# A change to a kernel

A Trainium2 kernel in raw Bass for eight cores. Each change is traced through the code before it is run; then its result is given, and at the end why.

## The inputs

The reference program's inputs, by name, type and shape, before any split over the cores:

~~~text
L0_attn_x: float32 [4, 2048, 2048]
L0_attn_wq: float32 [2048, 2048]
L0_attn_bq: float32 [2048]
L0_attn_wk: float32 [2048, 2048]
L0_attn_bk: float32 [2048]
L0_attn_wv: float32 [2048, 2048]
L0_attn_bv: float32 [2048]
L0_attn_gq: float32 [2048]
L0_attn_gk: float32 [2048]
L0_attn_w_mix: float32 [1, 5]
L0_attn_wo: float32 [2048, 2048]
L0_attn_bo: float32 [2048]
L0_ffn_w1: float32 [5632, 2048]
L0_ffn_w2: float32 [5632, 2048]
L0_ffn_w3: float32 [2048, 5632]
~~~

## The kernel

This version passes the check below. Parts that the changes do not touch are left out, as marked.

~~~python
import math
import numpy as np
import ml_dtypes
import concourse.bass as bass
import concourse.mybir as mybir
from concourse.bass_utils import run_bass_kernel_spmd
from contextlib import ExitStack
F32 = mybir.dt.float32
BF16 = mybir.dt.bfloat16
AX = mybir.AxisListType
ALU = mybir.AluOpType
ACT = mybir.ActivationFunctionType
L = 2048
DM = 2048
H = 16
HD = 128
HID = 5632
MYT = 1024
SCALE = float(HD) ** (-0.5)
EPS_RMS = 1e-6
EPS_LN = 1e-5
EPS_FFN = 1e-8
CH_SHIFTS = [0, 1, 2, 4, 8]
def compute_seq_shifts(num_shifts, max_len=2048):
# ... lines 25 to 30 left out
    else:
        positive = sorted(set((max(1, round(math.exp(math.log(max_s) * i / (half - 1)))) for i in range(half))))
        while len(positive) < half:
            new_vals = []
            for i in range(len(positive) - 1):
                mid = (positive[i] + positive[i + 1]) // 2
                if mid not in positive and mid not in new_vals:
                    new_vals.append(mid)
                if len(positive) + len(new_vals) >= half:
                    break
            if not new_vals:
                v = positive[-1] + 1
                while len(positive) + len(new_vals) < half and v <= max_s:
                    new_vals.append(v)
                    v += 1
# ... lines 46 to 51 left out
SEQ_SHIFTS = compute_seq_shifts(16, 2048)
NS = len(SEQ_SHIFTS)
DUP = 48
NW = DUP + 256
NST = 4
RW = 22
PARTS = [(0, 1), (2, 3)]
def key_groups():
    use = {}
    for si, s in enumerate(SEQ_SHIFTS):
        for t in range(8):
            use.setdefault(((t - s) // 8, (t - s) % 8), []).append((si, t))
    out = []
    for o in sorted({o for o, _ in use}):
# ... lines 66 to 75 left out
GROUPS = key_groups()
NG = len(GROUPS)
OFFS = sorted({g[0] for g in GROUPS})
def row_of(o):
    r = DUP + (o if o >= -DUP else o + 256)
    assert 0 <= r and r + 128 <= NW
    return r
STRIPS = ([("K", st, tuple(range(16)), 1) for st in range(4)]
# ... lines 84 to 89 left out
NSTRIP = len(STRIPS)
CB = [0]
for _s in STRIPS:
    CB.append(CB[-1] + len(_s[2]))
NU = 8 * NSTRIP
NQ0 = 160
NL0 = NU - 32
LASTP = len(PARTS) - 1
US_MM = 0.216
def unit(u):
    return STRIPS[u // 8] + (u % 8,)
S_OF = {(s[0], s[1], s[3]): i for i, s in enumerate(STRIPS)}
DV_N, AC_N, SQ_N = {}, {}, {}
# ... lines 103 to 110 left out
NKQ = len(SQ_N)
# ... lines 112 to 122 left out
            at = u0 - 7 + tb if tb <= 5 else u0 + tb - 6
            for q in range(4):
                per.setdefault(at, []).append(("X", half, tb, q))
    for S in range(1, NSTRIP):
        fu = 8 * S
        for i in range(len(STRIPS[S][2])):
            if S <= 20:
                at = fu - 7 + i if i < 6 else fu - 1
            else:
                at = fu - 8 + i
            per.setdefault(at, []).append(("W", S, i))
    out = []
    for at in sorted(per):
        for pc in per[at]:
            out.append(pc + (at,) if pc[0] == "X" else pc + (0, at))
    return out
FEED = feed_table()
NF = len(FEED)
W_IDX = {(p[1], p[2]): k for k, p in enumerate(FEED) if p[0] == "W"}
X_IDX = {}
for _k, _p in enumerate(FEED):
    if _p[0] == "X":
        X_IDX.setdefault((_p[1], _p[2], _p[3]), []).append(_k)
C_SC = 1.1
C_AV = 1.1
PAIRS = [(gi, bi, si, t) for gi, g in enumerate(GROUPS) for bi, prs in enumerate(g[2]) for (si, t) in prs]
NP = len(PAIRS)
GP = [0]
for _g in GROUPS:
    GP.append(GP[-1] + sum(len(x) for x in _g[2]))
RUNS = []
GR = [0]
for _gi, _g in enumerate(GROUPS):
    for _si in range(NS):
        _bt = [(bi, t) for bi, prs in enumerate(_g[2]) for (si, t) in prs if si == _si]
        for _i in range(0, len(_bt), 2):
            _b = _bt[_i:_i + 2]
            assert all(x[1] - x[0] == _b[0][1] - _b[0][0] for x in _b)
            assert len(_b) == 1 or _b[1][0] == _b[0][0] + 1
            RUNS.append((_gi, _b[0][0], _si, _b[0][1], len(_b)))
    GR.append(len(RUNS))
NR = len(RUNS)
assert sum(r[4] for r in RUNS) == NP
BG = ([("sc", st, i, C_SC * RUNS[i][4] + 0.3) for st in range(4) for i in range(NR)]
      + [("rmix", 0, 0, 6.0)]
      + [("sma", st, 0, 3.0) for st in range(4)] + [("smb", st, 0, 2.5) for st in range(4)]
      + [("av", st, i, C_AV) for st in range(4) for i in range(NP)])
S_SSQ = 8 * (S_OF[("Q", 3, 0)] + 1) + 1
def make_plan():
    slots = []
    pos = 0
    debt = 0.0
    nu = 0
    trq = []
    tr_slot = {}
    prev_cost = 0.0
    need = [[(st, tb) for st in PARTS[p] for tb in range(8)] for p in range(len(PARTS))]
    while nu < NU:
        v = len(slots)
        u = None
        if nu < NQ0:
            u = nu
        else:
            p = (nu - NQ0) // 32
            if all(k in tr_slot for k in need[p]):
                u = nu
        tr = []
        done_bg = pos >= len(BG)
        while trq and v >= NQ0 - 8 + trq[0][1] and len(tr) < ((8 if done_bg else 2) if u is None else 1):
            tr.append(trq.pop(0))
        for k in tr:
            tr_slot[k] = v
        if u is None:
            T = 4.0
            nf = 0
        else:
            T = len(STRIPS[u // 8][2]) * 3 * US_MM
            nf = sum(1 for f in FEED if f[4] == u)
        avail = T - prev_cost - 0.8 * nf + debt
        a = pos
        while pos < len(BG) and avail > 0:
            kind, st, i, c = BG[pos]
            if kind == "sc" and v < 8 * S_OF[("Q", st, 0)] + 9:
                break
            if kind == "rmix" and v < S_SSQ + 8:
                break
            if kind == "av" and (v < 137 + 8 * st or (st >= 2 and (st - 2, 7) not in tr_slot)
                                 or (st >= 2 and tr_slot[(st - 2, 7)] >= v)):
                break
            avail -= c
            pos += 1
            if kind == "av" and i == NP - 1:
                trq += [(st, tb) for tb in range(8)]
        debt = min(avail, 0.0)
        slots.append({"u": u, "bg": (a, pos), "tr": tr})
        prev_cost = 0.8 * len(tr)
        if u is not None:
            k = STRIPS[u // 8][0]
            prev_cost += {"K": 0.9, "Q": 6.0, "V": 0.0}.get(k, 2.4 if u >= NL0 else 0.0)
            nu += 1
    assert pos == len(BG) and not trq
    return slots
PLAN = make_plan()
NSLOT = len(PLAN)
SLOT_OF = {s["u"]: v for v, s in enumerate(PLAN) if s["u"] is not None}
SM_SLOT = {}
for _v, _s in enumerate(PLAN):
    for _i in range(*_s["bg"]):
        if BG[_i][0] == "sma":
            SM_SLOT[BG[_i][1]] = _v
TR_N = {}
for _s in PLAN:
    for _k in _s["tr"]:
        TR_N[_k] = len(TR_N)
NTR0 = len(TR_N)
GT = 528
GAM = {}
_g = 0
for _v in range(2, NSLOT - 34):
    for _i in range(0 if PLAN[_v]["u"] is not None and _v < 160 and _v % 8 == 7 else 3):
        if _g < GT:
            GAM.setdefault(_v, []).append(_g)
            _g += 1
assert _g == GT
S_GAM = max(max(GAM), SM_SLOT[3]) + 1
TR_BEFORE = sum(len(_s["tr"]) for _s in PLAN[:S_GAM])
FW = [(w, 0, h) for w in (0, 1) for h in (0, 1)]
for _c in range(44):
    if _c + 1 < 44:
        FW += [(w, _c + 1, h) for w in (0, 1) for h in (0, 1)]
    if _c >= 1:
        FW += [(2, _c - 1, h) for h in (0, 1)]
FW += [(2, 43, h) for h in (0, 1)]
FW_N = {f: i for i, f in enumerate(FW)}
GC = 4
def ap(t, off, dims, p0=0, np_=128):
    a = t.ap()
    return bass.AP(tensor=a.tensor, offset=a.offset + p0 * a.ap[0][0] + off,
                   ap=[[a.ap[0][0], np_]] + [list(d) for d in dims])
def dap(t_ap, off, dims):
    return bass.AP(tensor=t_ap.tensor, offset=off, ap=[list(d) for d in dims])
def build_nc(debug=False):
    nc = bass.Bass("TRN2", target_bir_lowering=False)
    ins = {}
    for nm, shp in [
        ("xT", [2, 8, 128, 2048]), ("xn", [8, 128, 2048]),
        ("wq", [4, 16, 128, 512]), ("wk", [4, 16, 128, 512]), ("wv", [4, 16, 128, 512]),
        ("wo", [4, 16, 128, 512]),
        ("bq", [DM]), ("bk", [DM]), ("bv", [DM]), ("bo", [DM]), ("gq", [DM]), ("gk", [DM]),
        ("wmix", [1, 5]), ("w1", [44, 128, 2048]), ("w2", [44, 128, 2048]), ("w3", [44, 128, 2048]),
        ("cid", [128, 128]), ("cones", [128, 128]),
    ]:
        ins[nm] = nc.dram_tensor(nm, shp, F32, kind="ExternalInput").ap()
    y_out = nc.dram_tensor("y", [8, 128, 2048], F32, kind="ExternalOutput").ap()
    k_h = nc.dram_tensor("k_h", [4, 8, NW, 512], F32).ap()
    v_h = nc.dram_tensor("v_h", [4, 8, NW, 512], F32).ap()
    rk_h = nc.dram_tensor("rk_h", [NW, 8], F32).ap()
    p_h = nc.dram_tensor("p_h", [4, 8, 128, 512], F32).ap()
    base = (nc._sbuf_addr_for_side("left") + 63) // 64 * 64
    top = nc._sbuf_addr_for_side("right")
    o = [base]
    def sb(name, cols, dt=F32, at=None):
        nb = cols * (2 if dt == BF16 else 4)
        if at is None:
            at = o[0]
            o[0] += (nb + 31) // 32 * 32
            assert o[0] <= top, name
        return nc.alloc_sbuf_tensor_at(name, [128, cols], dt, offset=at)
# ... lines 291 to 294 left out
    gacc = sb("gacc", GT)
    gcol = sb("gcol", 4)
    th = sb("th", 8)
    ssq = sb("ssq", 96)
    rr = sb("rr", 24)
# ... lines 300 to 311 left out
    acc = sb("acc", 16384)
    ab = [sb("ab0", 4096, at=o_acc), sb("ab1", 4096, at=o_acc + 49152)]
    kv = sb("kv", 6144, at=o_acc + 16384)
    cst = sb("cst", 2048, at=o_acc + 40960)
    o_w = o[0]
# ... lines 317 to 319 left out
    ev = sb("ev", 1024)
    pad = sb("pad", 544)
    o_sc = o[0]
    sc = sb("sc", 2048)
    gam = sb("gam", 1536)
    junk = sb("junk", 512)
    fw = sb("fw", 4096, at=o_sc)
    q12 = [sb("q12_%d" % i, 2048, BF16, at=o_w + 2048 * s) for i, s in enumerate((10, 12, 16, 18))]
    qa = sb("qa", 1024, BF16, at=o_w + 2048 * 14)
    sig = [sb("sig0", 512, at=o_w + 2048 * 15), pad]
    sth = [sb("sth%d" % i, 2048, BF16, at=o_w + 4096 * i) for i in range(5)]
    assert o_stg == o_w + RW * 2048
    q3 = [sb("q3_%d" % i, 2048, BF16, at=o_w + 2048 * 20 + 4096 * i) for i in range(4)]
    es = ExitStack()
    bank = [es.enter_context(nc.psum_tensor("bank%d" % i, [128, 512], F32))[:] for i in range(6)]
    pair = es.enter_context(nc.psum_tensor("pair", [128, 1024], F32))
    bank += [pair[:, 0:512], pair[:, 512:1024]]
    def sem(name):
        return es.enter_context(nc.semaphore(name))
    c_ld = sem("c_ld")
    stg_ld = [sem("stg_ld%d" % i) for i in range(4)]
    ac_hi = sem("ac_hi")
    dv_lo = sem("dv_lo")
    pe_u = sem("pe_u")
    pe_w = sem("pe_w")
    dv_ev = sem("dv_ev")
    ac_ev = sem("ac_ev")
    ac_sq = sem("ac_sq")
    dv_q = sem("dv_q")
    k_st = [[sem("k_st%d%d" % (st, b)) for b in range(2)] for st in range(4)]
    v_st = [[sem("v_st%d%d" % (st, b)) for b in range(2)] for st in range(4)]
    p_st = [sem("p_st%d" % b) for b in range(2)]
    cst_ld = [sem("cst_ld%d" % i) for i in range(4)]
    kv_ld = [sem("kv_ld%d" % i) for i in range(3)]
    dv_s = sem("dv_s")
    dv_p = sem("dv_p")
    gam_ld = [sem("gam_ld%d" % i) for i in range(3)]
    ac_g = sem("ac_g")
    dv_g = sem("dv_g")
    pe_g = sem("pe_g")
    dv_r = sem("dv_r")
    ac_r = sem("ac_r")
    rk_st = sem("rk_st")
    rk_ld = sem("rk_ld")
    dv_sm = sem("dv_sm")
    ac_ex = sem("ac_ex")
    dv_sb = sem("dv_sb")
    pe_tr = sem("pe_tr")
    ac_tr = sem("ac_tr")
    dv_tr = sem("dv_tr")
    p_ld = [sem("p_ld%d" % i) for i in range(4)]
    x_ld = [sem("x_ld%d" % i) for i in range(2)]
    bo_ld = sem("bo_ld")
    dv_xr = sem("dv_xr")
    dv_bo = sem("dv_bo")
    dv_ln = sem("dv_ln")
    ac_ln = sem("ac_ln")
    dv_x2 = sem("dv_x2")
    fw_ld = [sem("fw_ld%d" % i) for i in range(4)]
    dv_fq = sem("dv_fq")
    pe_g1 = sem("pe_g1")
    ac_sg = sem("ac_sg")
    dv_mu = sem("dv_mu")
# ... lines 383 to 390 left out
    def wait_unit(e, u):
        S, tb = u // 8, u % 8
        if tb < 7:
            e.wait_ge(pe_u, 7 * S + tb + 1)
        else:
            e.wait_ge(pe_w, CB[S + 1])
    def wait_evac(e, u):
        if u in DV_N:
            e.wait_ge(dv_ev, DV_N[u])
        else:
            e.wait_ge(ac_ev, AC_N[u])
    def ev_sem(u):
        kind, st, _, half, tb = unit(u)
        if kind == "K":
            return k_st[st][tb % 2], (32 * (tb // 2 + 1) if half == 1 else 128 + 16 * (tb // 2 + 1))
        if kind == "V":
            return v_st[st][tb % 2], (64 + 32 * (tb // 2 + 1) if half == 1 else 16 * (tb // 2 + 1))
        return p_st[tb % 2], 16 * ((u - NQ0) // 2 + 1)
    def wait_ev(e, u):
        if u < 2:
            return
        kind = unit(u - 2)[0]
        if kind != "Q":
            s, val = ev_sem(u - 2)
            e.wait_ge(s, val)
        if kind in ("K", "Q"):
            e.wait_ge(ac_sq, SQ_N[u - 2])
        if kind == "Q":
            e.wait_ge(dv_q, q_count(u - 2))
    def q_count(u):
        return 8 * unit(u)[1] + unit(u)[4] + 1
    def bank_of(u):
        return bank[u % 6]
    def xs_ap(tb, lo, j, n=1):
        return ap(xs, tb * 4096 + lo * 2048 + j * 128, [[1, 128 * n]])
    def w_ap(ci, lo):
        return ap(ws, (ci % RW) * 1024 + lo * 512, [[1, 512]])
    def acc_ap(ds, tb):
        return ap(acc, ds * 4096 + tb * 512, [[1, 512]])
    def feeds_of(u):
        return [k for k in range(NF) if FEED[k][4] == u]
    FEEDS = {u: [] for u in range(-1, NU)}
    for k in range(NF):
        FEEDS[FEED[k][4]].append(k)
    def piece_dst(k, lo):
        f = FEED[k]
        if f[0] == "W":
            return w_ap(CB[f[1]] + f[2], lo)
        return xs_ap(f[2], lo, 4 * f[3], 4)
    KV_CNT = {}
    kvn = [0, 0, 0]
    for kvi in range(8):
        for gi, g in enumerate(GROUPS):
            r = kvi * NG + gi
            kvn[r % 3] += 16
            KV_CNT[r] = kvn[r % 3]
    K_CST = {}
    Q_CST = {}
    BV_CST = {}
# ... lines 450 to 459 left out
    for st in range(4):
        cn[st] += 16
        BV_CST[st] = cn[st]
    RK_CNT = 16 * len(OFFS)
# ... lines 464 to 466 left out
    def _(e):
        st_ = {"lo": 0, "tr": 0}
        def need_piece(k):
            if k + 1 > st_["lo"]:
                e.wait_ge(dv_lo, k + 1)
                st_["lo"] = k + 1
        def proj(u):
            kind, st, js, half, tb = unit(u)
            S = u // 8
# ... lines 476 to 485 left out
            for i, j in enumerate(js):
                if tb == 0:
                    need_piece(W_IDX[(S, i)])
                if u < NQ0 and S in (0, 4, 16) and j % 4 == 0:
                    lst = X_IDX[(half, tb, j // 4)]
                    need_piece(lst[1] if S == 16 else lst[0])
# ... lines 492 to 499 left out
        def tr_ao(st, tb):
            n = TR_N[(st, tb)]
            if n == TR_BEFORE:
                e.wait_ge(dv_g, 2)
            elif n == 0:
                e.wait_ge(dv_s, 4 * NR)
            if tb == 0:
                e.wait_ge(dv_p, (st + 1) * NP)
            if n >= 2:
                e.wait_ge(dv_tr, n - 1)
            for h in range(4):
                m = e.transpose(bank[6 + n % 2][:, h * 128:(h + 1) * 128],
                                ap(ab[st % 2], tb * 512 + h * 128, [[1, 128]]), ident[:])
            m.then_inc(pe_tr, 1)
        def tr_x2(tb):
            e.wait_ge(dv_x2, tb + 1)
            for ds in range(4):
                n = NTR0 + 4 * tb + ds
                e.wait_ge(dv_tr, n - 1)
                for h in range(4):
                    m = e.transpose(bank[6 + n % 2][:, h * 128:(h + 1) * 128],
                                    ap(acc, ds * 4096 + tb * 512 + h * 128, [[1, 128]]), ident[:])
                m.then_inc(pe_tr, 1)
        XB = (2, 3)
        YB = (4, 5)
        def first(c, q):
            w, hf = q % 2, q // 2
            bk = bank[(YB if w else XB)[hf]]
            if c == 0:
                if w == 0:
# ... lines 530 to 535 left out
            for j in range(16):
                if hf == 0 and j % 8 == 0:
                    e.wait_ge(dv_fq, FW_N[(w, c, j // 8)] + 1)
                qw = ap(q12[(2 * c + w) % 4], j * 128, [[1, 128]])
# ... lines 540 to 545 left out
        def second(g):
            e.wait_ge(dv_fq, FW_N[(2, GC * g + GC - 1, 1)] + 1)
            for tb in range(8):
                if tb % 4 == 0:
                    e.wait_ge(dv_sl, 2 * (GC * g + GC - 1) + tb // 4 + 1)
                for ds in range(4):
                    n = g * 32 + tb * 4 + ds
                    bk = bank[G2[n % 4]]
                    if n >= 4:
                        e.wait_ge(dv_ad, n - 3)
# ... lines 556 to 565 left out
        e.wait_ge(c_ld, 48)
        for v in range(NSLOT + 2):
            u = PLAN[v]["u"] if v < NSLOT else None
            if u is not None:
                proj(u)
            if v == NSLOT:
                first(0, 0)
            if v == NSLOT + 1:
                first(0, 1)
            if v == S_GAM:
                e.wait_ge(dv_g, 1)
                if TR_BEFORE:
                    e.wait_ge(dv_tr, TR_BEFORE)
                e.matmul(bank[6][:, 0:3], ones[:], gcol[:, 0:3], start=True, stop=True).then_inc(pe_g, 1)
            if v < NSLOT:
                for st, tb in PLAN[v]["tr"]:
                    tr_ao(st, tb)
            tb = v - (NSLOT - 8) - 2
            if 0 <= tb < 8:
                tr_x2(tb)
        for c in range(44):
            for q in range(2 if c == 0 else 0, 4):
                first(c, q)
            if c % GC == 0 and c > 0:
                second(c // GC - 1)
        second(44 // GC - 1)
    @bl.vector
    def _(e):
        vs = {"p": 0}
        def self_p(val):
            if val > vs["p"]:
                e.wait_ge(dv_p, val)
                vs["p"] = val
        def evac(u):
            kind, st, js, half, tb = unit(u)
            bk = bank_of(u)
            eb = ap(ev, (u % 2) * 512, [[1, 512]])
            if kind == "K":
                wait_unit(e, u)
                wait_ev(e, u)
                t_, val = K_CST[u // 8]
                if tb == 0:
                    e.wait_ge(cst_ld[t_], val)
                e.tensor_tensor(eb, bk, ap(cst, t_ * 512, [[1, 512]]), ALU.add).then_inc(dv_ev, 1)
            elif kind == "Q":
                wait_unit(e, u)
                wait_ev(e, u)
                if tb == 0:
                    for t_ in (1, 2, 3):
                        e.wait_ge(cst_ld[t_], Q_CST[u // 8][t_])
                    if st >= 2:
                        e.wait_ge(dv_s, (st - 1) * NR)
                e.tensor_tensor(eb, bk, ap(cst, 512, [[1, 512]]), ALU.add).then_inc(dv_ev, 1)
                e.drain(fusable=True)
                e.tensor_tensor(ap(pad, 8, [[136, 4], [1, 128]]),
                                ap(ev, (u % 2) * 512, [[128, 4], [1, 128]]),
                                ap(cst, 1024, [[128, 4], [1, 128]]), ALU.mult)
                e.drain(fusable=True)
                e.tensor_copy(ap(pad, 0, [[136, 4], [1, 8]]), ap(pad, 128, [[136, 4], [1, 8]]))
                qm = ap(ab[st % 2], tb * 512, [[128, 4], [1, 128]])
                e.tensor_scalar(qm, ap(pad, 8, [[136, 4], [1, 128]]), wm[:, 0:1], None, ALU.mult)
                for ci in range(1, 5):
                    e.drain(fusable=True)
                    e.scalar_tensor_tensor(qm, ap(pad, 8 - CH_SHIFTS[ci], [[136, 4], [1, 128]]),
                                           wm[:, ci:ci + 1], qm, ALU.mult, ALU.add)
                e.drain(fusable=True)
                e.tensor_tensor(qm, qm, ap(cst, 1536, [[128, 4], [1, 128]]), ALU.mult).then_inc(dv_q, 1)
            elif u >= NL0:
                i = u - NL0
                ds = st
                wait_unit(e, u)
                if tb == 0:
                    e.wait_ge(p_ld[ds], 16)
                e.tensor_tensor(acc_ap(ds, tb), bk, acc_ap(ds, tb), ALU.add).then_inc(dv_ev, 1)
                e.wait_ge(x_ld[u % 2], 16 * (i // 2 + 1))
                e.drain(fusable=True)
                e.tensor_tensor(acc_ap(ds, tb), acc_ap(ds, tb), eb, ALU.add).then_inc(dv_xr, 1)
                if tb == 0:
                    e.wait_ge(bo_ld, 16 * (ds + 1))
                e.drain(fusable=True)
                e.tensor_tensor(acc_ap(ds, tb), acc_ap(ds, tb), pad[:, 0:512], ALU.add).then_inc(dv_bo, 1)
        def low(k):
            e.wait_ge(ac_hi, k + 1)
            e.tensor_tensor(piece_dst(k, 1), ap(stg, (k % 4) * 512, [[1, 512]]), piece_dst(k, 0),
                            ALU.subtract).then_inc(dv_lo, 1)
        def tr_low(n, tb, j0):
            e.wait_ge(ac_tr, n + 1)
            e.tensor_tensor(xs_ap(tb, 1, j0, 4), bank[6 + n % 2], xs_ap(tb, 0, j0, 4),
                            ALU.subtract).then_inc(dv_tr, 1)
        def kv_wait(kvi, gi):
            r = kvi * NG + gi
            e.wait_ge(kv_ld[r % 3], KV_CNT[r])
        def score(st, i):
            gi, b0, si, t0, n = RUNS[i]
            r = st * NG + gi
            if i == 0:
                e.wait_ge(dv_q, 8 * st + 8)
            if i == GR[gi]:
                kv_wait(st, gi)
            e.drain(fusable=True)
            e.tensor_tensor(pair[:, 0:512 * n], ap(ab[st % 2], t0 * 512, [[1, 512 * n]]),
                            ap(kv, (r % 3) * 2048 + b0 * 512, [[1, 512 * n]]), ALU.mult)
            e.drain(fusable=True)
            e.tensor_reduce(ap(sc, st * 512 + t0 * 64 + si, [[64, n], [16, 4]]),
                            ap(pair, 0, [[512, n], [128, 4], [1, 128]]), AX.X, ALU.add).then_inc(dv_s, 1)
        last_av = {}
        def attend(st, i):
            gi, bi, si, t = PAIRS[i]
            n = st * NP + i
            r = (4 + st) * NG + gi
            if i == 0:
                e.wait_ge(dv_sb, st + 1)
                e.wait_ge(cst_ld[st], BV_CST[st])
                if st >= 2:
                    e.wait_ge(pe_tr, max(TR_N[(st - 2, x)] for x in range(8)) + 1)
            if i == GP[gi]:
                kv_wait(4 + st, gi)
            fresh = (st, t) not in last_av
            if not fresh:
                self_p(last_av[(st, t)] + 1)
            last_av[(st, t)] = n
            for h in range(4):
                dst = ap(ab[st % 2], t * 512 + h * 128, [[1, 128]])
                m = e.scalar_tensor_tensor(
                    dst, ap(kv, (r % 3) * 2048 + bi * 512 + h * 128, [[1, 128]]),
                    ap(sc, st * 512 + (t * 4 + h) * 16 + si, [[1, 1]]),
                    ap(cst, st * 512 + h * 128, [[1, 128]]) if fresh else dst, ALU.mult, ALU.add)
            m.then_inc(dv_p, 1)
        def rmix():
            e.wait_ge(rk_ld, RK_CNT)
            e.wait_ge(ac_r, 1)
            e.tensor_scalar(rt[:, 0:8], rr[:, 16:24], SCALE, None, ALU.mult)
            e.drain(fusable=True)
            for si, s in enumerate(SEQ_SHIFTS):
                t0 = 0
                while t0 < 8:
                    of, tp = (t0 - s) // 8, (t0 - s) % 8
                    n = min(8 - t0, 8 - tp)
                    e.tensor_tensor(ap(rmat, t0 * 16 + si, [[16, n]]), rt[:, t0:t0 + n],
                                    ap(rkg, OFFS.index(of) * 8 + tp, [[1, n]]), ALU.mult)
                    t0 += n
        def soft_a(st):
            s3 = ap(sc, st * 512, [[64, 8], [16, 4], [1, 16]])
            e.drain(fusable=True)
            e.tensor_tensor(s3, s3, ap(rmat, 0, [[16, 8], [0, 4], [1, 16]]), ALU.mult)
            e.drain(fusable=True)
            s2 = ap(sc, st * 512, [[16, 32], [1, 16]])
            e.tensor_reduce(mx[:, 0:32], s2, AX.X, ALU.max)
            e.drain(fusable=True)
            e.tensor_tensor(s2, s2, ap(mx, 0, [[1, 32], [0, 16]]), ALU.subtract).then_inc(dv_sm, 1)
        def soft_b(st):
            s2 = ap(sc, st * 512, [[16, 32], [1, 16]])
            e.wait_ge(ac_ex, st + 1)
            e.drain(fusable=True)
            e.tensor_reduce(mx[:, 0:32], s2, AX.X, ALU.add)
            e.drain(fusable=True)
            e.reciprocal(mx[:, 0:32], mx[:, 0:32])
            e.drain(fusable=True)
            e.tensor_tensor(s2, s2, ap(mx, 0, [[1, 32], [0, 16]]), ALU.mult).then_inc(dv_sb, 1)
        def stats(tb, st_t, mv_t, rs_t, done):
            e.drain(fusable=True)
            for ds in range(4):
                e.bn_stats(st_t[:, tb * 24 + ds * 6: tb * 24 + ds * 6 + 6], acc_ap(ds, tb))
            e.drain(fusable=True)
            e.bn_aggr(mv_t[:, 2 * tb:2 * tb + 2], st_t[:, tb * 24:tb * 24 + 24])
            e.drain(fusable=True)
            e.tensor_scalar(rs_t[:, 2 * tb:2 * tb + 1], mv_t[:, 2 * tb + 1:2 * tb + 2], EPS_LN, None, ALU.add)
            e.drain(fusable=True)
            e.reciprocal(rs_t[:, 2 * tb:2 * tb + 1], rs_t[:, 2 * tb:2 * tb + 1]).then_inc(done, 1)
        def norm(tb, mv_t, rs_t, ready, done):
            e.wait_ge(ready, tb + 1)
            a4 = ap(acc, tb * 512, [[4096, 4], [1, 512]])
            e.drain(fusable=True)
            e.tensor_scalar(a4, a4, mv_t[:, 2 * tb:2 * tb + 1], rs_t[:, 2 * tb + 1:2 * tb + 2],
                            ALU.subtract, ALU.mult).then_inc(done, 1)
        def quant(f):
            w, c, h = FW[f]
            dst = ap((q12[(2 * c + w) % 4] if w < 2 else q3[c % 4]), h * 1024, [[1, 1024]])
            src = ap(fw, (f % 4) * 1024, [[1, 1024]])
            e.wait_ge(fw_ld[f % 4], 16 * (f // 4 + 1))
            if w < 2 and c >= 2:
                e.wait_ge(pe_g1, 4 * (c - 1))
            if w == 2 and c >= 4:
                e.wait_ge(pe_g2, 32 * (c // 4))
            if f == 0:
                e.wait_ge(pe_w, CB[NSTRIP - 2])
            if w == 0 and c == 1 and h == 0:
                e.wait_ge(pe_w, CB[NSTRIP])
            if w == 2 and c == 0 and h == 0:
                e.wait_ge(dv_xr, 32)
            e.drain(fusable=True)
            e.tensor_scalar(qa[:], src, th[:, 4 + w:5 + w], None, ALU.is_lt)
            e.drain(fusable=True)
            e.scalar_tensor_tensor(dst, src, th[:, w:w + 1], qa[:], ALU.is_gt, ALU.subtract).then_inc(dv_fq, 1)
        def gate(c, hf):
            e.wait_ge(ac_sg, 2 * c + hf + 1)
            e.wait_ge(pe_g1, 4 * c + 2 * hf + 2)
            e.tensor_tensor(sig[hf][:, 0:512], sig[hf][:, 0:512], bank[(4, 5)[hf]], ALU.mult).then_inc(dv_mu, 1)
        def hid_low(c, hf):
            e.wait_ge(ac_sh, 2 * c + hf + 1)
            e.tensor_tensor(ap(sth[c % 5], 1024 + hf * 512, [[1, 512]]), sig[hf][:, 0:512],
                            ap(sth[c % 5], hf * 512, [[1, 512]]), ALU.subtract).then_inc(dv_sl, 1)
        def add2(g, tb):
            for ds in range(4):
                n = g * 32 + tb * 4 + ds
                e.wait_ge(pe_g2, n + 1)
                if n >= 1:
                    e.wait_ge(dv_ad, n)
                e.tensor_tensor(acc_ap(ds, tb), bank[(0, 1, 6, 7)[n % 4]], acc_ap(ds, tb),
                                ALU.add).then_inc(dv_ad, 1)
        e.wait_ge(c_ld, 48)
        for k in FEEDS[-1]:
            low(k)
        for v in range(NSLOT + 3):
            pu = PLAN[v - 1]["u"] if 1 <= v <= NSLOT else None
            u = PLAN[v]["u"] if v < NSLOT else None
            if pu is not None:
                evac(pu)
            tb = v - (NSLOT - 8) - 2
            if 0 <= tb < 8:
                norm(tb, lnmv, lnrs, ac_ln, dv_x2)
            if 1 <= v <= NSLOT:
                for st, tb in PLAN[v - 1]["tr"]:
                    tr_low(TR_N[(st, tb)], tb, 4 * st)
            tb = v - (NSLOT - 8) - 3
            if 0 <= tb < 8:
                for ds in range(4):
                    tr_low(NTR0 + 4 * tb + ds, tb, 4 * ds)
            if u is not None:
                for k in FEEDS[u]:
                    low(k)
            tb = v - (NSLOT - 8) - 1
            if 0 <= tb < 8:
                stats(tb, lnst, lnmv, lnrs, dv_ln)
            if u is not None and NSLOT - 16 + 2 <= v < NSLOT - 16 + 6:
                quant(v - (NSLOT - 16 + 2))
            if v == S_SSQ:
                e.wait_ge(ac_sq, NKQ)
                e.tensor_reduce(rt[:, 0:24], ap(ssq, 0, [[4, 24], [1, 4]]), AX.X, ALU.add)
                e.drain(fusable=True)
                e.tensor_scalar(rt[:, 0:24], rt[:, 0:24], 1.0 / DM, EPS_RMS, ALU.mult, ALU.add)
                e.drain(fusable=True)
                e.reciprocal(rt[:, 0:24], rt[:, 0:24]).then_inc(dv_r, 1)
            if v == S_GAM:
                e.wait_ge(ac_g, GT)
                e.tensor_reduce(gcol[:, 0:3], ap(gacc, 0, [[176, 3], [1, 176]]), AX.X, ALU.add).then_inc(dv_g, 1)
            if v == S_GAM + 1:
                e.wait_ge(pe_g, 1)
                e.tensor_scalar(gcol[:, 0:3], bank[6][:, 0:3], 1.0 / (HID * DM), EPS_FFN, ALU.mult, ALU.add)
                e.drain(fusable=True)
                e.tensor_scalar(th[:, 0:3], gcol[:, 0:3], 0.5, None, ALU.mult)
                e.tensor_scalar(th[:, 4:7], gcol[:, 0:3], -0.5, None, ALU.mult).then_inc(dv_g, 1)
            if v < NSLOT:
                for b in range(*PLAN[v]["bg"]):
                    kind, st, i, _ = BG[b]
                    if kind == "sc":
                        score(st, i)
                    elif kind == "av":
                        attend(st, i)
                    elif kind == "rmix":
                        e.wait_ge(dv_s, 4 * NR)
                        rmix()
                    elif kind == "sma":
                        soft_a(st)
                    elif kind == "smb":
                        soft_b(st)
        for c in range(44):
            if c + 1 < 44:
                for w in (0, 1):
                    for h in (0, 1):
                        quant(FW_N[(w, c + 1, h)])
            gate(c, 0)
            if c >= 1:
                quant(FW_N[(2, c - 1, 0)])
            hid_low(c, 0)
            if c >= 1:
                quant(FW_N[(2, c - 1, 1)])
            gate(c, 1)
            hid_low(c, 1)
            if c % GC == 0 and c > 0:
                for tb in range(8):
                    add2(c // GC - 1, tb)
# ... lines 848 to 856 left out
    def _(e):
        def unit_work(u):
# ... lines 859 to 861 left out
            if kind in ("K", "Q"):
                e.wait_ge(dv_ev, DV_N[u])
                col = ((64 + tb * 4 + st) if kind == "Q" else (half * 32 + tb * 4 + st))
                if kind == "K":
                    e.dma_start(out=dap(k_h, ((st * 8 + tb) * NW + DUP + half * 128) * 512, [[512, 128], [1, 512]]),
                                in_=eb).then_inc(k_st[st][tb % 2], 16)
                    if half == 1:
                        e.dma_start(out=dap(k_h, (st * 8 + tb) * NW * 512, [[512, DUP], [1, 512]]),
                                    in_=ap(ev, (u % 2) * 512, [[1, 512]], 128 - DUP, DUP)).then_inc(k_st[st][tb % 2], 16)
                e.drain(fusable=True)
                e.activation(junk[:], eb, ACT.Square, accum_out=ssq[:, col:col + 1]).then_inc(ac_sq, 1)
            elif u < NL0:
                wait_unit(e, u)
                wait_ev(e, u)
                e.activation(eb, bk, ACT.Copy).then_inc(ac_ev, 1)
                e.wait_ge(ac_ev, AC_N[u])
                if kind == "V":
                    dst = dap(v_h, ((st * 8 + tb) * NW + DUP + half * 128) * 512, [[512, 128], [1, 512]])
                    e.dma_start(out=dst, in_=eb).then_inc(v_st[st][tb % 2], 16)
                    if half == 1:
                        e.dma_start(out=dap(v_h, (st * 8 + tb) * NW * 512, [[512, DUP], [1, 512]]),
                                    in_=ap(ev, (u % 2) * 512, [[1, 512]], 128 - DUP, DUP)).then_inc(v_st[st][tb % 2], 16)
                else:
                    dst = dap(p_h, (st * 8 + tb) * 65536, [[512, 128], [1, 512]])
                    e.dma_start(out=dst, in_=eb).then_inc(p_st[tb % 2], 16)
        def high(k):
            f = FEED[k]
            e.wait_ge(stg_ld[k % 4], 16 * (k // 4 + 1))
            if f[0] == "W":
                ci = CB[f[1]] + f[2]
                if ci >= RW:
                    e.wait_ge(pe_w, ci - RW + 1)
            elif f[4] >= 8:
                wait_unit(e, (24 if f[1] == 0 else 120) + f[2])
            e.activation(piece_dst(k, 0), ap(stg, (k % 4) * 512, [[1, 512]]), ACT.Copy).then_inc(ac_hi, 1)
        def tr_high(n, tb, j0):
            e.wait_ge(pe_tr, n + 1)
            if n < NTR0:
                wait_unit(e, 152 + tb)
            e.activation(xs_ap(tb, 0, j0, 4), bank[6 + n % 2], ACT.Copy).then_inc(ac_tr, 1)
        def root(tb, rs_t, ready, done):
            e.wait_ge(ready, tb + 1)
            e.activation(rs_t[:, 2 * tb + 1:2 * tb + 2], rs_t[:, 2 * tb:2 * tb + 1], ACT.Sqrt).then_inc(done, 1)
        for k in FEEDS[-1]:
            high(k)
        for v in range(NSLOT + 3):
            pu = PLAN[v - 1]["u"] if 1 <= v <= NSLOT else None
            u = PLAN[v]["u"] if v < NSLOT else None
            if 1 <= v <= NSLOT:
                for st, tb in PLAN[v - 1]["tr"]:
                    tr_high(TR_N[(st, tb)], tb, 4 * st)
            tb = v - (NSLOT - 8) - 3
            if 0 <= tb < 8:
                for ds in range(4):
                    tr_high(NTR0 + 4 * tb + ds, tb, 4 * ds)
            if pu is not None:
                unit_work(pu)
            if u is not None:
                for k in FEEDS[u]:
                    high(k)
            tb = v - (NSLOT - 8) - 1
            if 0 <= tb < 8:
                root(tb, lnrs, dv_ln, ac_ln)
            if v == S_SSQ:
                e.wait_ge(dv_r, 1)
                e.activation(rr[:, 0:24], rt[:, 0:24], ACT.Sqrt).then_inc(ac_r, 1)
                e.wait_ge(ac_r, 1)
                e.dma_start(out=dap(rk_h, DUP * 8, [[8, 128], [1024, 2], [1, 8]]),
                            in_=ap(rr, 0, [[8, 2], [1, 8]])).then_inc(rk_st, 16)
                e.dma_start(out=dap(rk_h, 0, [[8, DUP], [1, 8]]),
                            in_=ap(rr, 8, [[1, 8]], 128 - DUP, DUP)).then_inc(rk_st, 16)
            for st in range(4):
                if SM_SLOT[st] == v:
                    e.wait_ge(dv_sm, st + 1)
                    e.activation(ap(sc, st * 512, [[1, 512]]), ap(sc, st * 512, [[1, 512]]),
                                 ACT.Exp).then_inc(ac_ex, 1)
            for g in GAM.get(v, []):
                e.wait_ge(gam_ld[g % 3], 16 * (g // 3 + 1))
                gt = ap(gam, (g % 3) * 512, [[1, 512]])
                e.activation(gt, gt, ACT.Abs, accum_out=gacc[:, g:g + 1]).then_inc(ac_g, 1)
        for c in range(44):
            for hf in range(2):
                e.wait_ge(pe_g1, 4 * c + 2 * hf + 1)
                if c >= 1:
                    e.wait_ge(dv_sl, 2 * (c - 1) + hf + 1)
                elif hf == 0:
                    e.wait_ge(pe_w, CB[NSTRIP])
                    e.wait_ge(dv_bo, 32)
                e.activation(sig[hf][:, 0:512], bank[(2, 3)[hf]], ACT.Sigmoid).then_inc(ac_sg, 1)
                e.wait_ge(dv_mu, 2 * c + hf + 1)
                if c >= 5:
                    e.wait_ge(pe_g2, 32 * ((c - 5) // GC + 1))
                e.activation(ap(sth[c % 5], hf * 512, [[1, 512]]), sig[hf][:, 0:512],
                             ACT.Copy).then_inc(ac_sh, 1)
        for tb in range(8):
            root(tb, lnrs2, dv_l2, ac_l2)
    @bl.gpsimd
    def _(e):
        for kvi in range(8):
            st = kvi % 4
            src = k_h if kvi < 4 else v_h
            for b in range(2):
                e.wait_ge((k_st if kvi < 4 else v_st)[st][b], 192)
            for gi, (of, tp0, blocks) in enumerate(GROUPS):
                r = kvi * NG + gi
                nb = len(blocks)
                if r >= 3:
                    if r - 3 < 4 * NG:
                        e.wait_ge(dv_s, ((r - 3) // NG) * NR + GR[(r - 3) % NG + 1])
                    else:
                        e.wait_ge(dv_p, ((r - 3) // NG - 4) * NP + GP[(r - 3) % NG + 1])
                e.dma_start(out=ap(kv, (r % 3) * 2048, [[512, nb], [1, 512]]),
                            in_=dap(src, ((st * 8 + tp0) * NW + row_of(of)) * 512,
                                    [[512, 128], [NW * 512, nb], [1, 512]])).then_inc(kv_ld[r % 3], 16)
    @bl.sync
    def _(e):
        def piece(k):
            f = FEED[k]
            if k >= 4:
                e.wait_ge(dv_lo, k - 3)
            if f[0] == "W":
                kind, st, js, _ = STRIPS[f[1]]
                w = ins[{"K": "wk", "Q": "wq", "V": "wv"}.get(kind, "wo")]
                src = dap(w, (st * 16 + js[f[2]]) * 65536, [[512, 128], [1, 512]])
            else:
                src = dap(ins["xT"], (f[1] * 8 + f[2]) * 262144 + f[3] * 512, [[2048, 128], [1, 512]])
            e.dma_start(out=ap(stg, (k % 4) * 512, [[1, 512]]), in_=src).then_inc(stg_ld[k % 4], 16)
        def tile_in(dst_t, name, st):
            e.dma_start(out=ap(cst, dst_t * 512, [[1, 512]]),
                        in_=dap(ins[name], st * 512, [[0, 128], [1, 512]])).then_inc(cst_ld[dst_t], 16)
        def gam_in(g):
            if g >= 3:
                e.wait_ge(ac_g, g - 2)
            e.dma_start(out=ap(gam, (g % 3) * 512, [[1, 512]]),
                        in_=dap(ins[("w1", "w2", "w3")[g // 176]], ((g % 176) // 4) * 262144 + (g % 4) * 512,
                                [[2048, 128], [1, 512]])).then_inc(gam_ld[g % 3], 16)
        def xres(i):
            u = NL0 + i
            ds, tb = unit(u)[1], unit(u)[4]
            if i >= 2:
                e.wait_ge(dv_xr, i - 1)
            e.dma_start(out=ap(ev, (u % 2) * 512, [[1, 512]]),
                        in_=dap(ins["xn"], tb * 262144 + ds * 512, [[2048, 128], [1, 512]])).then_inc(x_ld[u % 2], 16)
        def bo_in(ds):
            if ds >= 1:
                e.wait_ge(dv_bo, 8 * ds)
            e.dma_start(out=pad[:, 0:512], in_=dap(ins["bo"], ds * 512, [[0, 128], [1, 512]])).then_inc(bo_ld, 16)
        def fw_in(f):
            w, c, h = FW[f]
            if f >= 4:
                e.wait_ge(dv_fq, f - 3)
            e.dma_start(out=ap(fw, (f % 4) * 1024, [[1, 1024]]),
                        in_=dap(ins[("w1", "w2", "w3")[w]], c * 262144 + h * 1024,
                                [[2048, 128], [1, 1024]])).then_inc(fw_ld[f % 4], 16)
# ... lines 1016 to 1025 left out
        for g in range(3):
            gam_in(g)
        for v in range(NSLOT):
            u = PLAN[v]["u"]
            if u is None:
                for g in GAM.get(v, []):
                    if g + 3 < GT:
# ... lines 1033 to 1035 left out
            if u == NL0:
                for b in range(2):
                    e.wait_ge(p_st[b], 16 * (NL0 - NQ0) // 2)
                e.wait_ge(dv_p, 4 * NP)
                e.wait_ge(pe_tr, NTR0)
                for ds in range(4):
# ... lines 1042 to 1049 left out
            for g in GAM.get(v, []):
                if g + 3 < GT:
                    gam_in(g + 3)
            if tb == 1 and S in (1, 2):
                e.wait_ge(dv_ev, 8 * S)
                tile_in((S + 1) % 2, "bk", S + 1)
            if tb == 1 and S == 3:
                e.wait_ge(dv_ev, 24)
                tile_in(0, "bk", 0)
            if tb == 1 and STRIPS[S][0] == "Q" and STRIPS[S][1] < 3:
                e.wait_ge(dv_ev, DV_N[8 * S_OF[("K", STRIPS[S][1], 0)] + 7])
                tile_in(0, "bk", STRIPS[S][1] + 1)
            if tb == 1 and STRIPS[S][0] == "K" and S >= 4:
                if STRIPS[S][1] >= 1:
                    e.wait_ge(dv_q, 8 * STRIPS[S][1])
# ... lines 1065 to 1077 left out
            if u >= NL0:
                i = u - NL0
                if i == 12:
                    e.wait_ge(dv_g, 2)
                    for f in range(4):
                        fw_in(f)
                if i + 2 < 32:
                    xres(i + 2)
                if tb == 7 and st_next(u) is not None:
                    bo_in(st_next(u))
        for f in range(4, len(FW)):
# ... lines 1089 to 1093 left out
        e.wait_ge(y_st, 128)
    blk.__exit__(None, None, None)
    return nc
def st_next(u):
    return STRIPS[u // 8 + 1][1] if u // 8 + 1 < NSTRIP else None
def strip_w(w):
    return np.asarray(w).reshape(4, 512, 16, 128).transpose(0, 2, 3, 1)
def make_core_inputs(inputs, core, shared):
    b = core // 2
    R = (core % 2) * MYT
    x = np.roll(np.asarray(inputs["L0_attn_x"])[b], -R, axis=0)
    xr = x.reshape(2, 128, 8, 16, 128)
    d = dict(shared)
    d["xT"] = xr.transpose(0, 2, 4, 3, 1).reshape(2, 8, 128, 2048)
    d["xn"] = x[:MYT].reshape(128, 8, 2048).transpose(1, 0, 2)
    return {k: np.ascontiguousarray(v) for k, v in d.items()}
def make_shared(inputs):
    d = {
# ... lines 1112 to 1122 left out
    }
    return {k: np.ascontiguousarray(v) for k, v in d.items()}
_ldw_patched = [False]
def _patch_ldw_opt():
    if _ldw_patched[0]:
        return
    import concourse.bass_utils as _bu
    _orig = _bu.run_command
    def _patched(argv, **kw):
        argv = ["--enable-ldw-opt=true" if a == "--enable-ldw-opt=false" else a for a in argv]
        return _orig(argv, **kw)
    _bu.run_command = _patched
    _ldw_patched[0] = True
def kernel(**inputs):
    _patch_ldw_opt()
# ... lines 1138 to 1142 left out
    for c in range(8):
        b = c // 2
        R = (c % 2) * MYT
# ... lines 1146 to 1152 left out
~~~

## The check

Each version is built for the chip and then run in the instruction-level simulator with its race detector on. The run must end, and the outputs must be finite and agree with the reference within bounds. A version can fail by a data race, a semaphore race, a deadlock, NaN or inf, wrong values, a read of memory that it has not written, or a refusal by the build. The simulator fills memory that was never written with NaN and refuses most reads of bytes that still belong to an earlier tile.

## Change 1, to the kernel above

~~~diff
--- before.py
+++ after.py
@@ -147,6 +147,14 @@
 C_AV = 1.1
 PAIRS = [(gi, bi, si, t) for gi, g in enumerate(GROUPS) for bi, prs in enumerate(g[2]) for (si, t) in prs]
 NP = len(PAIRS)
+C_AD = 0.78
+def by_dve(i):
+    return i % 2 == 0 or all(p[3] != PAIRS[i][3] for p in PAIRS[:i])
+PROD = {}
+for _st in range(4):
+    for _i in range(NP):
+        if not by_dve(_i):
+            PROD[(_st, _i)] = len(PROD)
 GP = [0]
 for _g in GROUPS:
     GP.append(GP[-1] + sum(len(x) for x in _g[2]))
@@ -166,7 +174,7 @@
 BG = ([("sc", st, i, C_SC * RUNS[i][4] + 0.3) for st in range(4) for i in range(NR)]
       + [("rmix", 0, 0, 6.0)]
       + [("sma", st, 0, 3.0) for st in range(4)] + [("smb", st, 0, 2.5) for st in range(4)]
-      + [("av", st, i, C_AV) for st in range(4) for i in range(NP)])
+      + [("av", st, i, C_AV if by_dve(i) else C_AD) for st in range(4) for i in range(NP)])
 S_SSQ = 8 * (S_OF[("Q", 3, 0)] + 1) + 1
 def make_plan():
     slots = []
@@ -253,6 +261,7 @@
     if _c >= 1:
         FW += [(2, _c - 1, h) for h in (0, 1)]
 FW += [(2, 43, h) for h in (0, 1)]
+PROD_AT = {k: p for p, k in PROD.items()}
 FW_N = {f: i for i, f in enumerate(FW)}
 GC = 4
 def ap(t, off, dims, p0=0, np_=128):
@@ -352,6 +361,7 @@
     cst_ld = [sem("cst_ld%d" % i) for i in range(4)]
     kv_ld = [sem("kv_ld%d" % i) for i in range(3)]
     dv_s = sem("dv_s")
+    ac_pr = sem("ac_pr")
     dv_p = sem("dv_p")
     gam_ld = [sem("gam_ld%d" % i) for i in range(3)]
     ac_g = sem("ac_g")
@@ -684,6 +694,12 @@
             if not fresh:
                 self_p(last_av[(st, t)] + 1)
             last_av[(st, t)] = n
+            if (st, i) in PROD:
+                k = PROD[(st, i)]
+                e.wait_ge(ac_pr, k + 1)
+                dst = ap(ab[st % 2], t * 512, [[1, 512]])
+                e.tensor_tensor(dst, dst, (junk, pad)[k % 2][:, 0:512], ALU.add).then_inc(dv_p, 1)
+                return
             for h in range(4):
                 dst = ap(ab[st % 2], t * 512 + h * 128, [[1, 128]])
                 m = e.scalar_tensor_tensor(
@@ -899,6 +915,20 @@
             if n < NTR0:
                 wait_unit(e, 152 + tb)
             e.activation(xs_ap(tb, 0, j0, 4), bank[6 + n % 2], ACT.Copy).then_inc(ac_tr, 1)
+        def product(st, i):
+            gi, bi, si, t = PAIRS[i]
+            k = PROD[(st, i)]
+            r = (4 + st) * NG + gi
+            e.wait_ge(kv_ld[r % 3], KV_CNT[r])
+            e.wait_ge(dv_sb, st + 1)
+            if k >= 2:
+                kst, ki = PROD_AT[k - 2]
+                e.wait_ge(dv_p, kst * NP + ki + 1)
+            for h in range(4):
+                m = e.activation((junk, pad)[k % 2][:, h * 128:(h + 1) * 128],
+                                 ap(kv, (r % 3) * 2048 + bi * 512 + h * 128, [[1, 128]]), ACT.Copy,
+                                 scale=ap(sc, st * 512 + (t * 4 + h) * 16 + si, [[1, 1]]))
+            m.then_inc(ac_pr, 1)
         def root(tb, rs_t, ready, done):
             e.wait_ge(ready, tb + 1)
             e.activation(rs_t[:, 2 * tb + 1:2 * tb + 2], rs_t[:, 2 * tb:2 * tb + 1], ACT.Sqrt).then_inc(done, 1)
@@ -935,6 +965,10 @@
                     e.wait_ge(dv_sm, st + 1)
                     e.activation(ap(sc, st * 512, [[1, 512]]), ap(sc, st * 512, [[1, 512]]),
                                  ACT.Exp).then_inc(ac_ex, 1)
+            for b in (range(*PLAN[v]["bg"]) if v < NSLOT else ()):
+                kind, st, i, _ = BG[b]
+                if kind == "av" and (st, i) in PROD:
+                    product(st, i)
             for g in GAM.get(v, []):
                 e.wait_ge(gam_ld[g % 3], 16 * (g // 3 + 1))
                 gt = ap(gam, (g % 3) * 512, [[1, 512]])
~~~

### Trace

1. Hunks in order.
 - `C_AD`, `by_dve`, `PROD`: which (st, i) pairs become ACT products.
 - `BG`: the "av" cost becomes `C_AV if by_dve(i) else C_AD`. This feeds `make_plan`, hence `PLAN`, `NSLOT`, `TR_N`, `GAM`, `S_GAM` and `TR_BEFORE`.
 - `PROD_AT`: the inverse map.
 - `ac_pr`: a new semaphore.
 - `attend`: for a PROD pair, wait `ac_pr`, then one add of `junk` or `pad` into `ab`, then `dv_p` +1.
 - `product`: ACT, four Copy activations with a `[P,1]` scale from `sc`, reading `kv` and writing `junk`/`pad`, then `ac_pr` +1.
 - ACT slot loop: products are issued after the Exp and before the gam work.

2. Operands. The Trainium skill's ScalarE page gives `func(scale * in + bias)` with scale as an immediate or a per-partition pointer. `sc`, `kv`, `junk` and `pad` are all SBUF fp32. The DVE add has SBUF inputs that both start at partition 0. This is legal.

3. Can `pad` be overwritten while Q evacuation uses it? The last Q unit is 111, evacuated at slot 112. "av" needs v >= 137, and `e.wait_ge(dv_sb, st + 1)` follows all scores, which follow `dv_q`. Closed. For `junk`, the squares feed `ac_sq`, then `dv_r`, on which ACT waits at S_SSQ. `fw` covers `junk` in its slot 3, but `fw_in` comes after sync's `e.wait_ge(dv_p, 4 * NP)` at NL0. The first `bo_in` call is left out and is not judged.

4. Double buffer: product k waits `dv_p >= kst*NP + ki + 1` for k-2, the DVE reader of the same half. `attend` waits `ac_pr, k+1`. Are `kv` slots reused too early? Gpsimd waits `dv_p` for the whole group, and each PROD `dv_p` follows its `ac_pr`. Closed. DVE accumulation in `ab` is held by `self_p(last_av + 1)`.

5. ACT/DVE order inside a slot: ACT does transposes, unit work, highs, Exp, then products. DVE does lows before its background. Of the `attend` calls, product k needs only earlier ones; its waits for `kv_ld` and `dv_sb` also rest on earlier work. No direct cycle here.

6. The cost change moves the plan. First the fixed part, `GAM`. Slots 2..159 are 158, minus the 20 with v % 8 == 7, so 138 * 3 = 414. The remaining 114 take 38 slots, 160..197. So max(GAM) = 197 and, with SM_SLOT[3] much earlier, `S_GAM` = 198, provided NSLOT >= 232.

7. What happens if a transpose lies in slot 198 itself? PE at slot 198 runs the gamma matmul, then `tr_ao`. The first of these has `n == TR_BEFORE`, so `e.wait_ge(dv_g, 2)`. The second `dv_g` increment is in DVE's `if v == S_GAM + 1` block, slot 199. But earlier in DVE's slot 199 comes `for st, tb in PLAN[v - 1]["tr"]: tr_low(...)`, which waits `ac_tr, n + 1`. ACT's `tr_high` waits `pe_tr, n + 1`, which PE gives only after `dv_g` 2. That is a closed cycle. So the question is whether PLAN[198]["tr"] is empty.

8. Quantities. NP = 16 * 8 = 128. `compute_seq_shifts` and `key_groups` are partly left out. The printed log formula with 8 positives up to 1024 gives 1, 3, 7, 20, 53, 141, 380, 1024; DUP = 48 fits 380 (floor(-380/8) = -48), and NW = 304 fits 1024 (48 + 128 + 128). With both signs, an even shift gives about 4 runs and an odd one 5, so NR is about 74. The lowest offset holds one shift with eight first uses, four at odd i, so PROD has 60 pairs per st. Cost per st: before 128 * 1.1 = 140.8; after 68 * 1.1 + 60 * 0.78 = 121.6.

9. Work before "av": 4 * (140.8 + 0.3 * 74) + 6 + 12 + 10 = 680. Budget from slot 49, with 16 pieces per strip (T = 10.368):
 - slots 49..95: 53.48 + 27.24 + 64.14 + 63.84 + 27.24 + 64.14 = 300.1;
 - slots 96..127: 63.84 + 27.24 + 64.14 + 50.94 (X reloads) = 206.2;
 - slots 128..159: 63.74 + 70.14 + 70.14 + 76.54 = 280.6.
 Total to slot 159: about 786.9. "sc" never starves, and debt carries overshoot, so sums hold.

10. From slot 160, u is None until all st 0 and st 1 transposes are placed, with T = 4.0.
 - Before the change: st 0's last pair starts when 786.9 + 4k > 819.7, so k = 9, slot 168. Four slots with two transposes each cost 6.4 in total. For st 1: 780.5 + 4k > 960.5, k = 46, slot 205. Transposes sit in 169..172 and 206..209; slot 198 is empty, which agrees with the passing kernel.
 - After: st 0: 786.9 + 4k > 800.8, k = 4, slot 163, transposes in 164..167. st 1: 780.5 + 4k > 922.4, k = 36, slot 195. `trq` is popped before the background of a slot, so st 1's transposes go at two per slot in 196, 197, 198, 199.

11. Slot 198 thus holds n = 12 and 13, and TR_BEFORE = 8 + 4 = 12. Sensitivity: slot 198 is hit whenever st 1 ends in slots 194..197. One run more or fewer moves the work by 1.2, so NR from about 70 to 78 still hits it.

12. Walk with these numbers. DVE slot 198 does `tr_low` 10 and 11, then the reduction sets `dv_g` = 1. PE finishes the gamma matmul, `pe_g` = 1, then enters `tr_ao` n = 12 and waits `dv_g` 2. DVE slot 199 waits `ac_tr` 13; ACT slot 199 waits `pe_tr` 13. DVE never reaches `e.wait_ge(pe_g, 1)` and the threshold writes. No other line increments `dv_g` among those printed.

13. Plan assertions: NSLOT stays near 280, so `_g == GT` holds and the module imports. The new buffers and waits themselves close. The fault met first is the cycle PE–ACT–DVE around `dv_g`, produced by the cheaper "av" cost pulling st 1's transposes onto S_GAM. The remaining uncertainty is the partly hidden shift and group code. The forecast is a deadlock.

Verdict before the run: it deadlocks (chance of passing: 9 in 100).

### Result

The version deadlocked.

~~~text
DeadlockException: Deadlock detected!
simulate(): machine quiescent with 5 timeline(s) still parked — deadlock:
  Core 0: DVE waits for ACT, ACT waits for PE, PE waits for DVE.
  Core 0: DVE is stuck at I-23675 (EventSemaphore, just before kernel.py:663): ac_tr (Sem155) is 12 and must be >= 13. ACT I-32296 (Activation, kernel.py:917) would add 1, but comes 2 instructions after I-32294, where ACT is stuck; 51 more instructions would add to it.
  Core 0: ACT is stuck at I-32294 (EventSemaphore, just before kernel.py:917): pe_tr (Sem154) is 12 and must be >= 13. PE I-8356 (Matmult, kernel.py:521) would add 1, but comes 5 instructions after I-8351, where PE is stuck; 51 more instructions would add to it.
  Core 0: PE is stuck at I-8351 (EventSemaphore, just before kernel.py:521): dv_g (Sem145) is 1 and must be >= 2. DVE I-23683 (TensorScalarPtr, kernel.py:833) would add 1, but comes 8 instructions after I-23675, where DVE is stuck.
  Core 0: PL is stuck at I-34488 (EventSemaphore, just before kernel.py:1007): dv_p (Sem140) is 266 and must be >= 268. DVE I-23688 (TensorScalarPtr, kernel.py:705) would add 1, but comes 13 instructions after I-23675, where DVE is stuck; 245 more instructions would add to it.
  Core 0: SP is stuck at I-36559 (EventSemaphore, just before kernel.py:1022): dv_lo (Sem106) is 424 and must be >= 425. DVE I-23697 (TensorTensor, kernel.py:659) would add 1, but comes 22 instructions after I-23675, where DVE is stuck; 55 more instructions would add to it.
~~~

## Trying a fix

Steps 7 and 12 found it: PE holds transpose n = 12 for dv_g 2, so pe_tr and ac_tr stay at 12 and DVE never reaches its second dv_g increment. The repair must put S_GAM on a slot without transposes; moving that constant shifts all its users together.

~~~diff
--- before.py
+++ after.py
@@ -254,4 +254,6 @@
 assert _g == GT
 S_GAM = max(max(GAM), SM_SLOT[3]) + 1
+while PLAN[S_GAM]["tr"]:
+    S_GAM += 1
 TR_BEFORE = sum(len(_s["tr"]) for _s in PLAN[:S_GAM])
 FW = [(w, 0, h) for w in (0, 1) for h in (0, 1)]
~~~

With PLAN[S_GAM]["tr"] empty, DVE reaches its second dv_g increment without waiting for a later transpose. S_GAM should move to about 200 and TR_BEFORE to 16; DVE drains those transposes before dv_g 1. That slot may also carry unit 160, whose left-out waits are a small risk, but DVE finishes the preceding lows first. A race in the product buffers, hidden so far, is the larger risk, though their waits appear closed. Chance of passing: 87 in 100.

The patched version passed the check.

The run confirms that with `S_GAM` moved off slots holding transposes the version ends and passes, race detector on; it was not run on a chip. The patch cures the fault and keeps the whole change. It places the gamma reduction and the threshold writes in a later slot. The new `S_GAM`, its `TR_BEFORE` and unit 160 sharing the slot are not printed by the run. The attempt's "must" is too strong: by the printed code, `S_GAM` could stay where it was if DVE's slot `S_GAM + 1` did the threshold writes before its `tr_low` calls.

## Why change 1 failed

The rule is that a release must not stand, in its own engine's program order, behind a wait that only work held back by that release can meet. A wait on earlier work of the held engine is harmless: `e.wait_ge(pe_g, 1)` also stands before the second `dv_g` increment, and PE gives `pe_g` before it is held. If `PLAN[S_GAM]["tr"]` is non-empty, the threshold writes stand behind such a wait.

`C_AD = 0.78` in `BG` made `make_plan` place st 1's transposes earlier. The kernel before the change has the same lines; what protected them was, by inference from the unprinted plan, an empty `tr` list at `S_GAM`. By the code a chip would hang too (not run): the Trainium skill's hang page names unsatisfiable waits as a cause.

The trace in hindsight. The trace's forecast was right. Step 7 found the ring and steps 10 to 12 put transposes on slot 198; the message confirms n = 12, and I-23675 to I-23683 fit n = 12 and 13 there. It also confirms NP = 128: 266 + 1 + 245 = 512 = 4 * 128, with 10 pairs of st 2 done.

Steps 8 to 10 rested on the left-out `STRIPS`, shift and group lines. The 74 runs, the 60 products per st and the slots 206 to 209 before the change are not settled by the message. Step 13's NSLOT "near 280" was a guess. The patched version settles that the new buffers and waits hold under the check.

To carry over. When a change alters costs that a planner turns into slots, recompute where the planned items land relative to fixed slots such as `S_GAM`. Check that a release needed by one engine is not issued behind a wait that depends on that engine's held work.
